# A change to a kernel

A Trainium2 kernel in Tile for eight cores. Each change is traced through the code before it is run; then its result is given, and at the end why.

## The inputs

From the reference program:

~~~python
kernel_name = 'mk_seq_postln_d1_jaxref_r8_ce12b5'
_drawn_inputs = setup_float32
def setup_float32(seed: int=0):
    np.random.seed(seed)
    _w = jnp.asarray
    def _L0_attn_setup():
        import jax, jax.numpy as jnp
        import numpy as np
        LN_EPS = 1e-05
        DENOM_EPS = 1e-06
        NUM_HEADS = 16
        def _layer_norm(x, gamma, beta):
            mu = jnp.mean(x, axis=-1, keepdims=True)
            var = jnp.mean(jnp.square(x - mu), axis=-1, keepdims=True)
            return (x - mu) * jax.lax.rsqrt(var + LN_EPS) * gamma + beta
        key = jax.random.key(0)
        k1, k2, k3 = jax.random.split(key, 3)
        B, L, D = (4, 512, 128)
        x = jax.random.normal(k1, (B, L, D), dtype=jnp.float32)
        gamma = jnp.ones((D,), dtype=jnp.float32)
        beta = jnp.zeros((D,), dtype=jnp.float32)
        Wqkv = jax.random.normal(k2, (D, 3 * D), dtype=jnp.float32) / np.sqrt(D)
        Wout = jax.random.normal(k3, (D, D), dtype=jnp.float32) / np.sqrt(D)
        return {'x': x, 'gamma': gamma, 'beta': beta, 'Wqkv': Wqkv, 'Wout': Wout}
    _L0_attn_in = _L0_attn_setup()
    def _L0_ffn_setup():
        import jax, jax.numpy as jnp
        import numpy as np
        B, S, D, E, F = (2, 256, 128, 14, 256)
        key = jax.random.key(0)
        k = jax.random.split(key, 4)
        h = jax.random.normal(k[0], (B, S, D), dtype=jnp.float32)
        router_w = jax.random.normal(k[1], (D, E), dtype=jnp.float32) * 0.02
        w1 = jax.random.uniform(k[2], (E, D, F), dtype=jnp.float32, minval=-1.0, maxval=1.0) * float(np.sqrt(6.0 / D))
        w2 = jax.random.uniform(k[3], (E, F, D), dtype=jnp.float32, minval=-1.0, maxval=1.0) * float(np.sqrt(6.0 / F))
        b1 = jnp.zeros((E, F), dtype=jnp.float32)
        b2 = jnp.zeros((E, D), dtype=jnp.float32)
        return {'h': h, 'router_w': router_w, 'w1': w1, 'b1': b1, 'w2': w2, 'b2': b2}
    _L0_ffn_in = _L0_ffn_setup()
    _d = {'L0_attn_x': _L0_attn_in['x'], 'L0_attn_gamma': _L0_attn_in['gamma'], 'L0_attn_beta': _L0_attn_in['beta'], 'L0_attn_Wqkv': _L0_attn_in['Wqkv'], 'L0_attn_Wout': _L0_attn_in['Wout'], 'L0_ffn_router_w': _L0_ffn_in['router_w'], 'L0_ffn_w1': _L0_ffn_in['w1'], 'L0_ffn_b1': _L0_ffn_in['b1'], 'L0_ffn_w2': _L0_ffn_in['w2'], 'L0_ffn_b2': _L0_ffn_in['b2']}
    _x0 = _d['L0_attn_x']
    _d['L0_attn_x'] = jax.random.normal(jax.random.fold_in(jax.random.key(0), 1), (2, 1024, 128), dtype=_x0.dtype)
    del _x0
    return _d
def setup_float32(seed=0):
    import zlib
    import numpy as np
    out = dict(_drawn_inputs(seed))
    spreads = {'L0_attn_gamma': (1.0, 0.6),
     'L0_attn_beta': (0.0, 0.1),
     'L0_ffn_b1': (0.0, 0.784),
     'L0_ffn_b2': (0.0, 0.769)}
    factors = {}
    for name, (base, spread) in spreads.items():
        noise = np.random.default_rng([zlib.crc32(name.encode()), seed]).standard_normal(out[name].shape)
        drawn = base * np.exp(spread * noise) if base else spread * noise
        out[name] = jnp.asarray(drawn.astype(out[name].dtype))
    for name, factor in factors.items():
        out[name] = (out[name] * factor).astype(out[name].dtype)
    return out
def setup_inputs():
    return {k: jnp.asarray(v).astype(jnp.bfloat16) for k, v in setup_float32(0).items()}
~~~

## The kernel

This version passes the check below.

~~~python
from contextlib import ExitStack
from concourse import mybir, bass
from concourse.libnrt import logical_to_physical_core_id, get_dma_mask_from_physical, PhysicalAddress
ACT = mybir.ActivationFunctionType
ALU = mybir.AluOpType
X = mybir.AxisListType.X
bf = mybir.dt.bfloat16
f32 = mybir.dt.float32
E, F, D, H, HD = 14, 256, 128, 16, 8
L = D - 1
W = (12, 1, 1, 0, 0, 1, 0, 10, 2)
def input_shard_spec():
    return {"L0_attn_x": ("core_a", ("core_b", "hbm"), None)}
def kernel(tc, ins, outs):
    nc = tc.nc
    x = ins["L0_attn_x"][:, :, :]
    gamma = ins["L0_attn_gamma"][:]
    beta = ins["L0_attn_beta"][:]
    wqkv = ins["L0_attn_Wqkv"][:, :]
    wout = ins["L0_attn_Wout"][:, :]
    wr = ins["L0_ffn_router_w"][:, :]
    w1 = ins["L0_ffn_w1"][:, :, :]
    b1 = ins["L0_ffn_b1"][:, :]
    w2 = ins["L0_ffn_w2"][:, :, :]
    b2 = ins["L0_ffn_b2"][:, :]
    out = outs[0][:, :, :]
    stack = ExitStack()
    G = [list(range(8))]
    V, S, T, GP = nc.vector, nc.scalar, nc.tensor, nc.gpsimd
    with (
        tc.sbuf_pool(name="sb", bufs=1) as P,
        tc.sbuf_pool(name="hidp", bufs=10) as HP,
        tc.psum_pool(name="ps", bufs=1) as PS,
        tc.manual_schedule(),
    ):
        def sb(shape, dt, name):
            return P.tile(shape, dt, name=name)
        def bank(b, name, n=128, dt=f32):
            return PS.tile([128, n], dt, name=name, offset=2048 * b)
        xb = sb([128, 2, D], bf, "xb")
        wq_s = sb([128, 3 * D], bf, "wq_s")
        wg = sb([128, 3 * D], bf, "wg")
        gam = sb([128, 1], bf, "gam")
        bet = sb([128, 1], bf, "bet")
        wo_s = sb([128, D], bf, "wo_s")
        w1raw = sb([128, E, F], bf, "w1raw")
        w1p = sb([128, E, F], bf, "w1p")
        w2s = sb([128, E, 2, D], bf, "w2s")
        wr_s = sb([128, E], bf, "wr_s")
        b2_s = sb([128, D], bf, "b2_s")
        GP.memset(b2_s[:], 0.0)
        nc.sync.dma_start(out=xb[:, 0, :], in_=x[0, 0:128, :])
        S.dma_start(out=xb[:, 1, :], in_=x[0, 128:256, :])
        nc.sync.dma_start(out=gam[:], in_=gamma.unsqueeze(1), allow_slow_non_contiguous=True)
        nc.sync.dma_start(out=wq_s[:], in_=wqkv)
        nc.sync.dma_start(out=bet[:], in_=beta.unsqueeze(1), allow_slow_non_contiguous=True)
        S.preload_act_table_set("natural_log_exp_and_others")
        def load_w1(a, b):
            nc.sync.dma_start(out=w1raw[:, a:b, :], in_=w1[a:b].rearrange("e d f -> d e f"))
        load_w1(0, 4)
        load_w1(4, 8)
        nc.sync.dma_start(out=wo_s[:], in_=wout)
        nc.sync.dma_start(out=wr_s[:], in_=wr)
        load_w1(8, E)
        nc.sync.dma_start(out=w1p[L:D, :, :], in_=b1.unsqueeze(0))
        nc.sync.dma_start(out=b2_s[0:E, :], in_=b2)
        ident = sb([128, 128], bf, "ident")
        GP.memset(ident[:], 0.0)
        GP.affine_select(out=ident[:], in_=ident[:], compare_op=ALU.not_equal, fill=1.0, base=0,
                         pattern=[[-1, 128]], channel_multiplier=1)
        m16 = sb([128, H], f32, "m16")
        GP.memset(m16[:], 1.0)
        GP.affine_select(out=m16[:], in_=m16[:], compare_op=ALU.is_ge, fill=0.0, base=0,
                         pattern=[[-HD, H]], channel_multiplier=1)
        GP.affine_select(out=m16[:], in_=m16[:], compare_op=ALU.is_ge, fill=0.0, base=HD - 1,
                         pattern=[[HD, H]], channel_multiplier=-1)
        cm = sb([128, 128], bf, "cm")
        GP.affine_select(out=cm[:], in_=ident[:], compare_op=ALU.not_equal, fill=-1.0, base=-L,
                         pattern=[[0, 128]], channel_multiplier=1)
        GP.affine_select(out=cm[:], in_=cm[:], compare_op=ALU.not_equal, fill=0.0, base=-2 * L,
                         pattern=[[1, 128]], channel_multiplier=1)
        dmy = sb([128, 256], bf, "dmy")
        V.memset(dmy[:], 0.0)
        pd = bank(5, "pd", 256)
        def warm(n):
            for _ in range(n):
                T.matmul(pd[:], lhsT=dmy[:, 0:128], rhs=dmy[:], start=True, stop=True)
        ones = sb([1, 256], bf, "ones")
        V.memset(ones[:], 1.0)
        neg1 = sb([128, 1], f32, "neg1")
        V.memset(neg1[:], -1.0)
        epsln = sb([128, 1], f32, "epsln")
        V.memset(epsln[:], 1e-5)
        epsd = sb([128, 1], f32, "epsd")
        V.memset(epsd[:], 1e-6)
        va = [sb([128, H, HD + 1], bf, f"va{j}") for j in range(2)]
        yT = [sb([128, 128], bf, f"yT{j}") for j in range(2)]
        for j in range(2):
            V.memset(va[j][:, :, HD:HD + 1], 1.0)
            V.memset(yT[j][96:128, :], 1.0)
        ident2 = sb([128, 128], bf, "ident2")
        V.tensor_scalar(out=ident2[:], in0=ident[:], scalar1=2.0, scalar2=None, op0=ALU.mult)
        vpid = V.partition_id()
        spid = nc.sync.partition_id()
        GP.tensor_tensor(out=wg[:], in0=wq_s[:], in1=gam[:].to_broadcast([128, 3 * D]), op=ALU.mult)
        pT = [bank(6 + j, f"pT{j}", 128, bf) for j in range(2)]
        pv = [bank(j, f"pv{j}") for j in range(2)]
        pk = [bank(2 + j, f"pk{j}") for j in range(2)]
        pq = bank(4, "pq", 256)
        for j in range(2):
            T.matmul(pk[j][:], lhsT=ones[:, 0:128], rhs=ones[:, 0:128], start=True, stop=False)
        T.matmul(pq[:], lhsT=ones[:, 0:128], rhs=ones[:], start=True, stop=False)
        warm(W[0])
        st1 = sb([128, 2, 6], f32, "st1")
        mv1 = sb([128, 2, 2], f32, "mv1")
        rs1 = sb([128, 2], f32, "rs1")
        for j in range(2):
            V.bn_stats(out=st1[:, j, :], in_=xb[:, j, :])
            V.bn_aggr(out=mv1[:, j, :], in_=st1[:, j, :])
            S.activation(out=rs1[:, j:j + 1], in_=mv1[:, j, 1:2], func=ACT.Ln, bias=epsln[:])
            S.activation(out=rs1[:, j:j + 1], in_=rs1[:, j:j + 1], func=ACT.Exp, scale=-0.5)
        zed = sb([128, 1024], bf, "zed")
        GP.memset(zed[:], 0.0)
        gat = [nc.dram_tensor(f"gat{j}", [8, 128, 128], bf) for j in range(2)]
        pio = sb([128, 1], f32, "pio")
        GP.iota(pio[:], pattern=[[0, 1]], base=0, channel_multiplier=1, allow_small_or_imprecise_dtypes=True)
        xh = [sb([128, D], bf, f"xh{j}") for j in range(2)]
        xnT = [sb([128, 128], bf, f"xnT{j}") for j in range(2)]
        for j in range(2):
            V.tensor_scalar(out=xh[j][:], in0=xb[:, j, :], scalar1=mv1[:, j, 0:1], scalar2=rs1[:, j:j + 1],
                            op0=ALU.subtract, op1=ALU.mult)
            T.transpose(pT[j][:], xh[j][:], ident[:])
            T.matmul(pk[j][:], lhsT=bet[:].to_broadcast([128, 128]), rhs=wq_s[:, D:2 * D], start=False, stop=False)
            T.matmul(pv[j][:], lhsT=bet[:].to_broadcast([128, 128]), rhs=wq_s[:, 2 * D:3 * D], start=True, stop=False)
        for j in range(2):
            V.tensor_copy(xnT[j][:], pT[j][:])
        for j in range(2):
            T.matmul(pk[j][:], lhsT=xnT[j][:], rhs=wg[:, D:2 * D], start=False, stop=True)
            T.matmul(pv[j][:], lhsT=xnT[j][:], rhs=wg[:, 2 * D:3 * D], start=False, stop=True)
        T.matmul(pq[:], lhsT=wq_s[:, 0:D], rhs=bet[:].to_broadcast([128, 256]), start=False, stop=False)
        for j in range(2):
            T.matmul(pq[:, j * 128:(j + 1) * 128], lhsT=wg[:, 0:D], rhs=xnT[j][:], start=False, stop=(j == 1))
        pws = {}
        def center(h, b):
            pws[h] = bank(b, f"pw{h}", 512)
            T.matmul(pws[h][:], lhsT=cm[:], rhs=w1raw[:, 2 * h:2 * h + 2, :].rearrange("p e f -> p (e f)"), start=True, stop=True)
        def center_out(eng, h):
            o, i = w1p[0:L, 2 * h:2 * h + 2, :], pws[h][0:L, :].rearrange("p (e f) -> p e f", e=2)
            if eng is S:
                S.activation(out=o, in_=i, func=ACT.Copy)
            else:
                V.tensor_copy(o, i)
        ek = [sb([128, D], bf, f"ek{j}") for j in range(2)]
        ks = [sb([128, D], bf, f"ks{j}") for j in range(2)]
        def vh(j):
            return pv[j][:].rearrange("p (h e) -> p h e", h=H)
        S.activation(out=ek[0][:], in_=pk[0][:], func=ACT.Exp, bias=neg1[:])
        S.activation(out=ek[1][:], in_=pk[1][:], func=ACT.Exp, bias=neg1[:])
        S.activation(out=va[1][:, :, 0:HD], in_=vh(1), func=ACT.Copy)
        V.tensor_copy(va[0][:, :, 0:HD], vh(0))
        for j in range(2):
            V.scalar_tensor_tensor(out=ks[j][:], in0=ek[j][:], scalar=1.0, in1=pk[j][:], op0=ALU.min, op1=ALU.max)
        center(0, 6)
        center(1, 7)
        pkk = bank(2, "pkk", 36)
        for j in range(2):
            for g in range(4):
                T.matmul(pkk[32 * g:32 * g + 32, :], lhsT=ks[j][:, 32 * g:32 * g + 32], rhs=va[j][:, 4 * g:4 * g + 4, :],
                         start=(j == 0), stop=(j == 1))
        center(2, 0)
        center(3, 1)
        kvc = sb([128, 36], bf, "kvc")
        V.tensor_copy(kvc[:], pkk[:])
        kva = sb([128, 8, 4, 9], bf, "kva")
        with tc.collective(replica_groups=G, shared_outs=[kva[:]], sems=1) as cc:
            inc = cc.remote_dma_broadcast_einops(kva[:].rearrange("p r a e -> p r (a e)"), kvc[:],
                                                 remote_sem=cc.sems[0], repeat="R p f -> S p R f")
            cc.wait_inc(cc.sems[0], inc, acquire=[kva[:]])
        V.memset(w2s[0:1, :, 0, 0:1], 0.0)
        nc.sync.dma_start(out=w2s[:, 0:7], in_=w2[0:7].rearrange("e (p c) d -> p e c d", c=2))
        nc.sync.dma_start(out=w2s[:, 7:14], in_=w2[7:14].rearrange("e (p c) d -> p e c d", c=2))
        for j in range(2):
            nc.sync.dma_start(out=gat[j][:, :, :].flatten().rearrange("(p f) -> p f", p=128), in_=zed[:])
        iob = sb([128, E, 128], bf, "iob")
        GP.iota(iob[:], pattern=[[1, E], [0, 128]], base=0, channel_multiplier=0, allow_small_or_imprecise_dtypes=True)
        eq = sb([128, 256], bf, "eq")
        qT = sb([128, 256], bf, "qT")
        S.activation(out=eq[:], in_=pq[:], func=ACT.Exp, bias=neg1[:])
        center_out(S, 0)
        V.scalar_tensor_tensor(out=qT[:], in0=eq[:], scalar=1.0, in1=pq[:], op0=ALU.min, op1=ALU.max)
        center_out(V, 1)
        center_out(S, 2)
        center_out(S, 3)
        pwr = bank(3, "pwr", E)
        T.matmul(pwr[:], lhsT=cm[:], rhs=wr_s[:], start=True, stop=True)
        center(4, 6)
        center_out(S, 4)
        center(5, 7)
        center(6, 2)
        wrh = sb([128, E], bf, "wrh")
        wrl = sb([128, E], bf, "wrl")
        warm(W[5])
        kvs = sb([128, 4, 9], f32, "kvs")
        mine = kva[:, bass.ds((vpid // 4) * 4, 4)].rearrange("p r a e -> p a e r")
        ksbd = sb([128, 4, 4, HD], bf, "ksbd")
        kvbd = sb([128, 4, 4, HD], bf, "kvbd")
        m44 = m16[:].rearrange("p (g a) -> p g a", g=4).unsqueeze(3).to_broadcast([128, 4, 4, HD])
        V.tensor_reduce(out=kvs[:, :, HD:HD + 1], in_=mine[:, :, HD:HD + 1, :], axis=X, op=ALU.add)
        V.tensor_tensor(out=ksbd[:], in0=kvs[:, :, HD:HD + 1].unsqueeze(1).to_broadcast([128, 4, 4, HD]), in1=m44, op=ALU.mult)
        V.tensor_reduce(out=kvs[:, :, 0:HD], in_=mine[:, :, 0:HD, :], axis=X, op=ALU.add)
        V.tensor_copy(wrh[:], pwr[:])
        V.tensor_tensor(out=kvbd[:], in0=kvs[:, :, 0:HD].unsqueeze(1).to_broadcast([128, 4, 4, HD]), in1=m44, op=ALU.mult)
        pden = bank(4, "pden", 256)
        T.matmul(pden[:], lhsT=ksbd[:].rearrange("p g a e -> p (g a e)"), rhs=qT[:], start=True, stop=True)
        center_out(V, 5)
        pr = [bank(j, f"pr{j}") for j in range(2)]
        for j in range(2):
            T.matmul(pr[j][:], lhsT=ident2[:], rhs=xb[:, j, :], start=True, stop=False)
        pnum = bank(6, "pnum", 256)
        T.matmul(pnum[:], lhsT=kvbd[:].rearrange("p g a e -> p (g a e)"), rhs=qT[:], start=True, stop=True)
        warm(W[6])
        lden = sb([128, 256], f32, "lden")
        rden = sb([128, 256], f32, "rden")
        attT = sb([128, 256], bf, "attT")
        cj = [slice(0, 128), slice(128, 256)]
        st2 = sb([128, 2, 6], f32, "st2")
        mv2 = sb([128, 2, 2], f32, "mv2")
        rs2 = sb([128, 2], f32, "rs2")
        for j in range(2):
            S.activation(out=lden[:, cj[j]], in_=pden[:, cj[j]], func=ACT.Ln, bias=epsd[:])
        for j in range(2):
            S.activation(out=rden[:, cj[j]], in_=lden[:, cj[j]], func=ACT.Exp, scale=-1.0)
        for j in range(2):
            V.tensor_tensor(out=attT[:, cj[j]], in0=pnum[:, cj[j]], in1=rden[:, cj[j]], op=ALU.mult)
            T.matmul(pr[j][:], lhsT=attT[:, cj[j]], rhs=wo_s[:], start=False, stop=True)
        center_out(S, 6)
        warm(W[7])
        ya = [sb([128, D], bf, f"ya{j}") for j in range(2)]
        pU = [bank(2 + 2 * j, f"pU{j}", 128, bf) for j in range(2)]
        V.bn_stats(out=st2[:, 0, :], in_=pr[0][:])
        V.tensor_tensor(out=wrl[:], in0=pwr[:], in1=wrh[:], op=ALU.subtract)
        V.bn_aggr(out=mv2[:, 0, :], in_=st2[:, 0, :])
        V.bn_stats(out=st2[:, 1, :], in_=pr[1][:])
        V.bn_aggr(out=mv2[:, 1, :], in_=st2[:, 1, :])
        for j in range(2):
            S.activation(out=rs2[:, j:j + 1], in_=mv2[:, j, 1:2], func=ACT.Ln, bias=epsln[:])
            S.activation(out=rs2[:, j:j + 1], in_=rs2[:, j:j + 1], func=ACT.Exp, scale=-0.5)
        S.preload_act_table_set("gelu_and_others")
        def y_scale(j):
            V.tensor_scalar(out=ya[j][:], in0=pr[j][:], scalar1=mv2[:, j, 0:1], scalar2=rs2[:, j:j + 1],
                            op0=ALU.subtract, op1=ALU.mult)
            T.transpose(pU[j][:], ya[j][:], ident[:])
        def y_out(j):
            V.tensor_copy(yT[j][0:L, :], pU[j][0:L, :])
        plog = [bank(3 + 2 * j, f"plog{j}", E) for j in range(2)]
        mx8 = sb([128, 2, 8], f32, "mx8")
        ix8 = sb([128, 2, 8], mybir.dt.uint32, "ix8")
        ixb = sb([128, 2], bf, "ixb")
        lg = sb([128, 2, E], f32, "lg")
        th = sb([128, 2, E], f32, "th")
        dn = sb([128, 2, E], f32, "dn")
        pp = sb([128, 2], f32, "pp")
        ixT = sb([128, 256], bf, "ixT")
        ohT = [sb([128, 128], bf, f"ohT{j}") for j in range(2)]
        mk = sb([128, E, 256], bf, "mk")
        GR = [(0, 0, 2), (0, 2, 4), (0, 6, 4), (0, 10, 4), (1, 0, 4), (1, 4, 4), (1, 8, 4), (1, 12, 2)]
        SLOT = [6, 0, 6, 4, 0, 6, 4, 0]
        POOL = (1, 3)
        NG = len(GR)
        phs, hids = {}, {}
        def logits(j):
            T.matmul(plog[j][:], lhsT=yT[j][:], rhs=wrh[:], start=True, stop=False)
            T.matmul(plog[j][:], lhsT=yT[j][:], rhs=wrl[:], start=False, stop=True)
        def up(g):
            j, a, n = GR[g]
            ph = PS.tile([128, 4, 2, 128], f32, name=f"ph{g}", offset=2048 * SLOT[g])
            for k in range(n):
                for c in range(2):
                    T.matmul(ph[:, k, c, :], lhsT=w1p[:, a + k, c::2], rhs=yT[j][:],
                             start=(k % 2 == 0 and c == 0), stop=(k % 2 == 1 and c == 1))
            phs[g] = ph
        def max_idx(j):
            V.max_index(out=ix8[:, j, :], in_max=mx8[:, j, :], in_values=plog[j][:])
        def index_T(j):
            pix = bank(4 - 2 * j, f"pix{j}")
            T.matmul(pix[:], lhsT=ixb[:, j:j + 1].to_broadcast([128, 128]), rhs=ident[:], start=True, stop=True)
            return pix
        def gelu(g):
            j, a, n = GR[g]
            hid = HP.tile([128, 4, 2, 128], bf, name="hid", tag="hid")
            S.activation(out=hid[:, 0:n], in_=phs[g][:, 0:n], func=ACT.Gelu)
            hids[g] = hid
        def mask_tile(j, a, n):
            c = slice(128 * j, 128 * j + 128)
            V.tensor_tensor(out=mk[:, a:a + n, c], in0=ixT[:, c].unsqueeze(1).to_broadcast([128, n, 128]),
                            in1=iob[:, a:a + n, :], op=ALU.is_equal)
        def mask_both(a, b):
            for e in range(a, b):
                V.tensor_scalar(out=mk[:, e, :], in0=ixT[:], scalar1=float(e), scalar2=None, op0=ALU.is_equal)
        def mult(g):
            j, a, n = GR[g]
            eng, step = (GP, 2) if g in POOL else (V, n)
            hm = []
            for k in range(0, n, step):
                t = HP.tile([128, 4, 2, 128], bf, name="hm", tag="hm")
                eng.tensor_tensor(
                    out=t[:, 0:step], in0=hids[g][:, k:k + step],
                    in1=mk[:, a + k:a + k + step, 128 * j:128 * j + 128].unsqueeze(2).to_broadcast([128, step, 2, 128]), op=ALU.mult)
                hm += [t[:, i] for i in range(step)]
            return hm
        def down(g, hm, k0=0, k1=4):
            j, a, n = GR[g]
            for k in range(k0, min(n, k1)):
                for c in range(2):
                    T.matmul(po[j][:], lhsT=hm[k][:, c, :], rhs=w2s[:, a + k, c, :],
                             start=(g in (0, 4) and k == 0 and c == 0), stop=((g, k, c) in ((3, 3, 1), (7, 1, 1))))
        def onehot_T(j):
            GP.tensor_scalar(out=ohT[j][:], in0=ixT[:, 128 * j:128 * j + 128], scalar1=pio[:], scalar2=None, op0=ALU.is_equal)
        st3 = sb([128, 2, 6], f32, "st3")
        mv3 = sb([128, 2, 2], f32, "mv3")
        rs3 = sb([128, 2], f32, "rs3")
        ep3 = sb([128, 2], f32, "ep3")
        res = [sb([128, D], bf, f"res{j}") for j in range(2)]
        yp = [sb([128, D], bf, f"yp{j}") for j in range(2)]
        def bias_mm(j):
            T.matmul(po[j][:], lhsT=ohT[j][:], rhs=b2_s[:], start=False, stop=False)
        def residual_mm(j):
            T.matmul(po[j][:], lhsT=ident[:], rhs=yp[j][:], start=False, stop=False)
        def final_stats(j):
            V.bn_stats(out=st3[:, j, :], in_=po[j][:])
            V.bn_aggr(out=mv3[:, j, :], in_=st3[:, j, :])
        def final_scale(j):
            V.tensor_scalar(out=res[j][:], in0=po[j][:], scalar1=mv3[:, j, 0:1], scalar2=rs3[:, j:j + 1],
                            op0=ALU.subtract, op1=ALU.mult)
        def gather(cc):
            for arm in tc.SwitchCoreId([mybir.EngineType.Pool], n=128):
                r = arm.logical % 8
                dst = logical_to_physical_core_id(arm.logical - r, arm.node_id_4)
                pa = PhysicalAddress.from_phys(dst, node_id=arm.node_id_4)
                if r != 0:
                    msk = get_dma_mask_from_physical(int(arm) % 128, dst)
                    for j in range(2):
                        cc.remote_dma(gat[j][r, :, :], res[j][:], remote_sem=cc.sems[j], pid=pa.pnc,
                                      routing_id=pa.rid, dma_engine_mask=msk)
                else:
                    tot = 0
                    for s in range(1, 8):
                        sp = logical_to_physical_core_id(arm.logical + s, arm.node_id_4)
                        tot += bin(get_dma_mask_from_physical(sp, dst)).count("1")
                    for j in range(2):
                        cc.wait_inc(cc.sems[j], tot, acquire=[gat[j][:, :, :]])
        cc = stack.enter_context(tc.collective(replica_groups=G, shared_outs=[gat[0][:, :, :], gat[1][:, :, :]], sems=2))
        cc.wait_entry_barrier(synchronizes=[gat[0][:, :, :], gat[1][:, :, :]])
        y_scale(0)
        warm(W[8])
        y_scale(1)
        y_out(0)
        y_out(1)
        logits(0)
        up(0)
        logits(1)
        up(1)
        gelu(0)
        gelu(1)
        def max_val(j):
            V.max(out=mx8[:, j, :], in_=plog[j][:])
        def diff(j):
            V.tensor_scalar(out=lg[:, j, :], in0=plog[j][:], scalar1=mx8[:, j, 0:1], scalar2=None, op0=ALU.subtract)
        def index_col(j):
            V.tensor_copy(ixb[:, j:j + 1], ix8[:, j, 0:1])
        max_val(0)
        max_idx(0)
        max_val(1)
        index_col(0)
        max_idx(1)
        diff(0)
        index_col(1)
        diff(1)
        pix0 = index_T(0)
        V.tensor_copy(ixT[:, 0:128], pix0[:])
        pix1 = index_T(1)
        V.tensor_copy(ixT[:, 128:256], pix1[:])
        mask_tile(0, 0, 6)
        onehot_T(0)
        up(2)
        up(3)
        gelu(2)
        S.activation(out=th[:], in_=lg[:], func=ACT.Tanh, scale=0.5)
        po = [bank(3, "po0"), bank(2, "po1")]
        mask_both(6, 7)
        hm0 = mult(0)
        hm1 = mult(1)
        up(4)
        down(0, hm0)
        mask_both(7, 9)
        V.tensor_scalar(out=dn[:], in0=th[:], scalar1=-1.0, scalar2=1.0, op0=ALU.mult, op1=ALU.add)
        mask_both(9, 11)
        V.reciprocal(out=dn[:], in_=dn[:])
        mask_both(11, 13)
        V.tensor_reduce(out=pp[:], in_=dn[:], axis=X, op=ALU.add)
        mask_both(13, E)
        gelu(3)
        up(5)
        hm2 = mult(2)
        V.tensor_scalar(out=pp[:], in0=pp[:], scalar1=2.0, scalar2=-float(E), op0=ALU.mult, op1=ALU.add)
        hm3 = mult(3)
        gelu(4)
        down(1, hm1, 0, 2)
        up(6)
        mask_tile(1, 0, 6)
        gelu(5)
        down(1, hm1, 2, 4)
        down(2, hm2)
        up(7)
        bias_mm(0)
        V.tensor_scalar(out=yp[0][:], in0=ya[0][:], scalar1=pp[:, 0:1], scalar2=None, op0=ALU.mult)
        GP.tensor_scalar(out=yp[1][:], in0=ya[1][:], scalar1=pp[:, 1:2], scalar2=None, op0=ALU.mult)
        hm4 = mult(4)
        down(3, hm3, 0, 2)
        residual_mm(0)
        onehot_T(1)
        GP.tensor_tensor(out=ep3[:], in0=pp[:], in1=pp[:], op=ALU.mult)
        GP.tensor_scalar(out=ep3[:], in0=ep3[:], scalar1=1e-5, scalar2=None, op0=ALU.mult)
        down(4, hm4)
        gelu(6)
        hm5 = mult(5)
        gelu(7)
        S.preload_act_table_set("natural_log_exp_and_others")
        hm6 = mult(6)
        hm7 = mult(7)
        down(3, hm3, 2, 4)
        down(5, hm5)
        residual_mm(1)
        down(6, hm6)
        bias_mm(1)
        down(7, hm7)
        def rstd3(j):
            S.activation(out=rs3[:, j:j + 1], in_=mv3[:, j, 1:2], func=ACT.Ln, bias=ep3[:, j:j + 1])
            S.activation(out=rs3[:, j:j + 1], in_=rs3[:, j:j + 1], func=ACT.Exp, scale=-0.5)
        final_stats(0)
        rstd3(0)
        final_stats(1)
        rstd3(1)
        for j in range(2):
            final_scale(j)
        gather(cc)
        ov = out.rearrange("b (s j q) d -> j (b s) (q d)", s=4, j=2)
        with tc.If(spid == 0):
            for j in range(2):
                nc.sync.dma_start(out=out[0, j * 128:(j + 1) * 128, :], in_=res[j][:])
            for j in range(2):
                nc.sync.dma_start(out=ov[j, 1:8], in_=gat[j][1:8, :, :].rearrange("r q d -> r (q d)"))
        stack.close()
~~~

## The check

Each version is built for the chip and then run in the instruction-level simulator with its race detector on. The run must end, and the outputs must be finite and agree with the reference within bounds. A version can fail by a data race, a semaphore race, a deadlock, NaN or inf, wrong values, a read of memory that it has not written, or a refusal by the build. The simulator fills memory that was never written with NaN and refuses most reads of bytes that still belong to an earlier tile. Tile gives a tile its slot at its first write; tiles of one tag take their slots in the order in which the code first writes them, while other ready work may be reordered; a deadlock over slots is found when the kernel is built. The race detector takes semaphore waits and drains, with what follows from them, as order. Queue order serves between TensorE's matmuls and transposes, except in the row-tile case below; on another engine it does not order a compute instruction's write after an earlier compute instruction's read, whatever the distance. It also counts as data races, when nothing orders them, two engines on one PSUM bank and 32-partition quadrant, reads included; two matmuls from different row tiles of one tiling mode into one bank and quadrant; and two Pool instructions in which different Q7 cores both read or both write the same 16 partitions, the cores being counted from each operand's start partition. A wait on an engine's compute instruction covers its earlier compute instructions. Most reads of SBUF or PSUM bytes last written under another tensor's name are refused, padding included.

## Change 1, to the kernel above

~~~diff
--- before.py
+++ after.py
@@ -8,7 +8,7 @@
 f32 = mybir.dt.float32
 E, F, D, H, HD = 14, 256, 128, 16, 8
 L = D - 1
-W = (12, 1, 1, 0, 0, 1, 0, 10, 2)
+W = (11, 1, 1, 0, 0, 1, 0, 10, 2)
 def input_shard_spec():
     return {"L0_attn_x": ("core_a", ("core_b", "hbm"), None)}
 def kernel(tc, ins, outs):
@@ -50,9 +50,9 @@
         b2_s = sb([128, D], bf, "b2_s")
         GP.memset(b2_s[:], 0.0)
         nc.sync.dma_start(out=xb[:, 0, :], in_=x[0, 0:128, :])
-        S.dma_start(out=xb[:, 1, :], in_=x[0, 128:256, :])
+        nc.sync.dma_start(out=xb[:, 1, :], in_=x[0, 128:256, :])
+        S.dma_start(out=wq_s[:], in_=wqkv)
         nc.sync.dma_start(out=gam[:], in_=gamma.unsqueeze(1), allow_slow_non_contiguous=True)
-        nc.sync.dma_start(out=wq_s[:], in_=wqkv)
         nc.sync.dma_start(out=bet[:], in_=beta.unsqueeze(1), allow_slow_non_contiguous=True)
         S.preload_act_table_set("natural_log_exp_and_others")
         def load_w1(a, b):
@@ -122,21 +122,28 @@
         zed = sb([128, 1024], bf, "zed")
         GP.memset(zed[:], 0.0)
         gat = [nc.dram_tensor(f"gat{j}", [8, 128, 128], bf) for j in range(2)]
-        pio = sb([128, 1], f32, "pio")
+        pio = sb([128, 1], bf, "pio")
         GP.iota(pio[:], pattern=[[0, 1]], base=0, channel_multiplier=1, allow_small_or_imprecise_dtypes=True)
         xh = [sb([128, D], bf, f"xh{j}") for j in range(2)]
         xnT = [sb([128, 128], bf, f"xnT{j}") for j in range(2)]
+        def beta_mm(j, kv):
+            p, c = (pk, D) if kv == "k" else (pv, 2 * D)
+            T.matmul(p[j][:], lhsT=bet[:].to_broadcast([128, 128]), rhs=wq_s[:, c:c + D], start=(kv == "v"), stop=False)
         for j in range(2):
             V.tensor_scalar(out=xh[j][:], in0=xb[:, j, :], scalar1=mv1[:, j, 0:1], scalar2=rs1[:, j:j + 1],
                             op0=ALU.subtract, op1=ALU.mult)
             T.transpose(pT[j][:], xh[j][:], ident[:])
-            T.matmul(pk[j][:], lhsT=bet[:].to_broadcast([128, 128]), rhs=wq_s[:, D:2 * D], start=False, stop=False)
-            T.matmul(pv[j][:], lhsT=bet[:].to_broadcast([128, 128]), rhs=wq_s[:, 2 * D:3 * D], start=True, stop=False)
+            if j == 0:
+                beta_mm(0, "k")
+                beta_mm(0, "v")
+                beta_mm(1, "k")
         for j in range(2):
             V.tensor_copy(xnT[j][:], pT[j][:])
         for j in range(2):
             T.matmul(pk[j][:], lhsT=xnT[j][:], rhs=wg[:, D:2 * D], start=False, stop=True)
             T.matmul(pv[j][:], lhsT=xnT[j][:], rhs=wg[:, 2 * D:3 * D], start=False, stop=True)
+            if j == 0:
+                beta_mm(1, "v")
         T.matmul(pq[:], lhsT=wq_s[:, 0:D], rhs=bet[:].to_broadcast([128, 256]), start=False, stop=False)
         for j in range(2):
             T.matmul(pq[:, j * 128:(j + 1) * 128], lhsT=wg[:, 0:D], rhs=xnT[j][:], start=False, stop=(j == 1))
@@ -263,20 +270,20 @@
         ixT = sb([128, 256], bf, "ixT")
         ohT = [sb([128, 128], bf, f"ohT{j}") for j in range(2)]
         mk = sb([128, E, 256], bf, "mk")
-        GR = [(0, 0, 2), (0, 2, 4), (0, 6, 4), (0, 10, 4), (1, 0, 4), (1, 4, 4), (1, 8, 4), (1, 12, 2)]
-        SLOT = [6, 0, 6, 4, 0, 6, 4, 0]
+        GR = [(0, 0, 2), (0, 2, 4), (0, 6, 4), (0, 10, 4), (1, 0, 4), (1, 4, 2), (1, 6, 2), (1, 8, 2), (1, 10, 2), (1, 12, 2)]
+        SLOT = [6, 0, 6, 4, 0, 6, 7, 4, 5, 0]
+        PRE = (6, 7, 8, 9)
         POOL = (1, 3)
-        NG = len(GR)
-        phs, hids = {}, {}
+        phs, hids, yms = {}, {}, {}
         def logits(j):
             T.matmul(plog[j][:], lhsT=yT[j][:], rhs=wrh[:], start=True, stop=False)
             T.matmul(plog[j][:], lhsT=yT[j][:], rhs=wrl[:], start=False, stop=True)
         def up(g):
             j, a, n = GR[g]
-            ph = PS.tile([128, 4, 2, 128], f32, name=f"ph{g}", offset=2048 * SLOT[g])
+            ph = PS.tile([128, n, 2, 128], f32, name=f"ph{g}", offset=2048 * SLOT[g])
             for k in range(n):
                 for c in range(2):
-                    T.matmul(ph[:, k, c, :], lhsT=w1p[:, a + k, c::2], rhs=yT[j][:],
+                    T.matmul(ph[:, k, c, :], lhsT=w1p[:, a + k, c::2], rhs=yms[g][:, k, :] if g in PRE else yT[j][:],
                              start=(k % 2 == 0 and c == 0), stop=(k % 2 == 1 and c == 1))
             phs[g] = ph
         def max_idx(j):
@@ -288,8 +295,13 @@
         def gelu(g):
             j, a, n = GR[g]
             hid = HP.tile([128, 4, 2, 128], bf, name="hid", tag="hid")
-            S.activation(out=hid[:, 0:n], in_=phs[g][:, 0:n], func=ACT.Gelu)
+            S.activation(out=hid[:, 0:n], in_=phs[g][:], func=ACT.Gelu)
             hids[g] = hid
+        def premask(g):
+            j, a, n = GR[g]
+            yms[g] = sb([128, n, 128], bf, f"ym{g}")
+            V.tensor_tensor(out=yms[g][:], in0=mk[:, a:a + n, 128 * j:128 * j + 128],
+                            in1=yT[j][:].unsqueeze(1).to_broadcast([128, n, 128]), op=ALU.mult)
         def mask_tile(j, a, n):
             c = slice(128 * j, 128 * j + 128)
             V.tensor_tensor(out=mk[:, a:a + n, c], in0=ixT[:, c].unsqueeze(1).to_broadcast([128, n, 128]),
@@ -308,14 +320,16 @@
                     in1=mk[:, a + k:a + k + step, 128 * j:128 * j + 128].unsqueeze(2).to_broadcast([128, step, 2, 128]), op=ALU.mult)
                 hm += [t[:, i] for i in range(step)]
             return hm
-        def down(g, hm, k0=0, k1=4):
+        def down(g, hm=None, k0=0, k1=4):
             j, a, n = GR[g]
+            if hm is None:
+                hm = [hids[g][:, k] for k in range(n)]
             for k in range(k0, min(n, k1)):
                 for c in range(2):
                     T.matmul(po[j][:], lhsT=hm[k][:, c, :], rhs=w2s[:, a + k, c, :],
-                             start=(g in (0, 4) and k == 0 and c == 0), stop=((g, k, c) in ((3, 3, 1), (7, 1, 1))))
+                             start=(g in (0, 4) and k == 0 and c == 0), stop=((g, k, c) in ((3, 3, 1), (9, 1, 1))))
         def onehot_T(j):
-            GP.tensor_scalar(out=ohT[j][:], in0=ixT[:, 128 * j:128 * j + 128], scalar1=pio[:], scalar2=None, op0=ALU.is_equal)
+            GP.tensor_tensor(out=ohT[j][:], in0=ixT[:, 128 * j:128 * j + 128], in1=pio[:].to_broadcast([128, 128]), op=ALU.is_equal)
         st3 = sb([128, 2, 6], f32, "st3")
         mv3 = sb([128, 2, 2], f32, "mv3")
         rs3 = sb([128, 2], f32, "rs3")
@@ -387,53 +401,60 @@
         gelu(2)
         S.activation(out=th[:], in_=lg[:], func=ACT.Tanh, scale=0.5)
         po = [bank(3, "po0"), bank(2, "po1")]
-        mask_both(6, 7)
+        hm1 = mult(1)
+        mask_both(6, 8)
         hm0 = mult(0)
-        hm1 = mult(1)
+        premask(6)
+        mask_both(8, 9)
+        V.tensor_scalar(out=dn[:], in0=th[:], scalar1=-1.0, scalar2=1.0, op0=ALU.mult, op1=ALU.add)
+        mask_both(9, 10)
         up(4)
         down(0, hm0)
-        mask_both(7, 9)
-        V.tensor_scalar(out=dn[:], in0=th[:], scalar1=-1.0, scalar2=1.0, op0=ALU.mult, op1=ALU.add)
-        mask_both(9, 11)
+        up(5)
+        up(6)
+        gelu(3)
+        hm2 = mult(2)
+        down(1, hm1, 0, 2)
+        down(2, hm2)
         V.reciprocal(out=dn[:], in_=dn[:])
-        mask_both(11, 13)
+        premask(7)
+        mask_both(10, 12)
         V.tensor_reduce(out=pp[:], in_=dn[:], axis=X, op=ALU.add)
-        mask_both(13, E)
-        gelu(3)
-        up(5)
-        hm2 = mult(2)
-        V.tensor_scalar(out=pp[:], in0=pp[:], scalar1=2.0, scalar2=-float(E), op0=ALU.mult, op1=ALU.add)
+        mask_both(12, E)
         hm3 = mult(3)
         gelu(4)
-        down(1, hm1, 0, 2)
-        up(6)
+        up(7)
+        premask(8)
+        premask(9)
+        V.tensor_scalar(out=pp[:], in0=pp[:], scalar1=2.0, scalar2=-float(E), op0=ALU.mult, op1=ALU.add)
         mask_tile(1, 0, 6)
+        down(1, hm1, 2, 4)
+        up(8)
         gelu(5)
-        down(1, hm1, 2, 4)
-        down(2, hm2)
-        up(7)
+        up(9)
+        V.tensor_scalar(out=yp[0][:], in0=ya[0][:], scalar1=pp[:, 0:1], scalar2=None, op0=ALU.mult)
         bias_mm(0)
-        V.tensor_scalar(out=yp[0][:], in0=ya[0][:], scalar1=pp[:, 0:1], scalar2=None, op0=ALU.mult)
-        GP.tensor_scalar(out=yp[1][:], in0=ya[1][:], scalar1=pp[:, 1:2], scalar2=None, op0=ALU.mult)
         hm4 = mult(4)
+        gelu(6)
+        residual_mm(0)
+        down(4, hm4)
+        hm5 = mult(5)
         down(3, hm3, 0, 2)
-        residual_mm(0)
+        GP.tensor_tensor(out=yp[1][:], in0=ya[1][:], in1=pp[:, 1:2].to_broadcast([128, 128]), op=ALU.mult)
         onehot_T(1)
         GP.tensor_tensor(out=ep3[:], in0=pp[:], in1=pp[:], op=ALU.mult)
         GP.tensor_scalar(out=ep3[:], in0=ep3[:], scalar1=1e-5, scalar2=None, op0=ALU.mult)
-        down(4, hm4)
-        gelu(6)
-        hm5 = mult(5)
-        gelu(7)
+        down(5, hm5)
+        for g in range(7, 10):
+            gelu(g)
         S.preload_act_table_set("natural_log_exp_and_others")
-        hm6 = mult(6)
-        hm7 = mult(7)
+        down(6)
+        down(7)
         down(3, hm3, 2, 4)
-        down(5, hm5)
+        down(8)
         residual_mm(1)
-        down(6, hm6)
         bias_mm(1)
-        down(7, hm7)
+        down(9)
         def rstd3(j):
             S.activation(out=rs3[:, j:j + 1], in_=mv3[:, j, 1:2], func=ACT.Ln, bias=ep3[:, j:j + 1])
             S.activation(out=rs3[:, j:j + 1], in_=rs3[:, j:j + 1], func=ACT.Exp, scale=-0.5)
~~~

### Trace

1. Hunks in order.
   - `W[0]` goes from 12 to 11: one fewer `warm` matmul into `pd`, bank 5.
   - Loads: `xb[:, 1, :]` moves to the sync queue and `wq_s` to the scalar queue.
   - `pio` becomes bf16. `beta_mm` reorders the beta matmuls over `pk` (banks 2, 3) and `pv` (banks 0, 1).
   - `GR` gets ten groups, with new `SLOT`, `PRE` and `yms`. `NG` goes.
   - `ph` is sized by `n`. `up` may take `yms[g]` as its moving operand.
   - `gelu` reads all of `phs[g]`. `premask` is new.
   - `down` may read `hids[g]` directly, and the stop moves to group 9.
   - `onehot_T` and `yp[1]` become Pool `tensor_tensor`.
   - The MoE tail is reordered over tags `hid` and `hm`, `mk`, `po` and the `ph` banks.

2. Loads and warm-up. `wq_s` is still written whole by one DMA, before `GP.tensor_tensor(out=wg[:], in0=wq_s[:], ...)` and the beta matmuls in program order. Tile makes the wait from the tile access, whichever queue issues. The two `xb` DMAs write disjoint middle indices. `dmy` is zero and `pd` is never read, so 11 against 12 changes no value.

3. Beta matmuls: does any start flag wipe a partial sum?
   - `pk[j]` is opened by the `ones` matmul with `start=True, stop=False`; `beta_mm(0,"k")` and `beta_mm(1,"k")` use start=False.
   - `pv[0]` is opened by `beta_mm(0,"v")` in the first loop and closed by the `xnT[0]` matmul.
   - `pv[1]` is opened by `beta_mm(1,"v")` at the end of trip j=0 of the third loop. Its `xnT[1]` matmul comes in trip j=1, with start=False.
   - A start flag clears the written-bits of its own bank only, and the four tiles lie in banks 0 to 3. Slices `c:c+D` are D:2D and 2D:3D, as before. The sums are the same.

4. PSUM plan. `[128, n, 2, 128]` f32 takes n·1024 bytes per partition: 2048 for n=2 (one bank), 4096 for n=4 (two banks).
   - g0 takes bank 6; g1 0-1; g2 6-7; g3 4-5; g4 0-1.
   - g5 takes bank 6; g6 7; g7 4; g8 5; g9 0.
   - `po` holds banks 3 and 2 throughout; no `ph` touches them.
   - `ph0` used to cover bank 7 too; now `ph2` is the first to take it, after `pw5`, whose reader `center_out(V, 5)` is far earlier.

   Each live tile has banks of its own, so `gelu(5)` on bank 6 beside `up` writes in bank 7, 4, 5 or 0 is no collision.

5. Is every earlier tenant read before its bank is retaken?
   - `up(4)` follows `gelu(1)`. `up(5)` and `up(6)` follow `gelu(2)`.
   - `up(7)` and `up(8)` follow `gelu(3)`, the sole reader of `ph3`. `up(9)` follows `gelu(4)`, the sole reader of `ph4`.
   - `up(3)` takes bank 4 after the copy of `pix0`, and bank 5 after `diff(1)`.
   - `po[0]` is first written in `down(0, hm0)`, after all reads of `plog0`; `po[1]` in `down(4, hm4)`, after the `ixT` copy of `pix1`.

   Every release precedes the claim in program order.

6. Start flags inside a group. For n=2 the (k,c) order is (0,0) start, (0,1), (1,0), (1,1) stop: 128 columns each, one bank. The first clears the bank's bits, and the rest find their columns clear and overwrite, as the Trainium skill's PSUM page describes. For n=4, k=2 starts the second bank. All columns are written before `gelu` reads `phs[g][:]`.

7. Masks before readers, written ranges of `mk`.
   - `mask_tile(0,0,6)` covers experts 0-5 for j=0. `mult(1)` reads 2-5 and `mult(0)` reads 0-1: covered.
   - `mask_both(6, 8)` precedes `premask(6)`, which reads 6-7 in columns 128:256.
   - (8,9) and (9,10) precede `mult(2)` (6-9) and `premask(7)` (8-9).
   - (10,12) and (12,E) precede `mult(3)` (10-13), `premask(8)` (10-11) and `premask(9)` (12-13).
   - `mask_tile(1, 0, 6)` precedes `mult(4)` (0-3) and `mult(5)` (4-5).

   No mask is read before it is written, and no written region has an earlier reader to overrun.

8. Does premasking keep the mathematics? For a selected token the mask is 1, so `yms` equals `yT`, row 127 included. That row is 1 (`V.memset(yT[j][96:128, :], 1.0)`, and `y_out` writes rows 0:127), so bias row `w1p[L:D]` is added. For an unselected token the whole column is 0, bias contribution included, so the pre-activation is 0. Gelu(0) is 0, which equals masking afterwards. The Trainium skill gives ±0 a per-function special result; Gelu's own value is 0. Products with 0 and 1 are exact in bf16.

9. `premask` shapes: output and `mk` slice `[128, 2, 128]`; `yT[1][:].unsqueeze(1).to_broadcast([128, 2, 128])`. Both SBUF inputs start at partition 0, so the Vector quadrant hazard does not arise. Each `ym{g}` is named apart and written whole before `up(g)` reads `yms[g][:, k, :]`. `up(6)` to `up(9)` all follow their `premask`. The growth is 4 × 512 bytes per partition, small.

10. Tags with `bufs=10`. `hid`: ten `gelu` calls, ten slots, no reuse. `hm`: groups 0, 2, 4, 5 give one tile each and Pool groups 1, 3 give two each, 8 in all. `mult(1)` before `mult(0)` changes only which slot each gets. No slot wait can deadlock.

11. Queue cycles under the manual schedule.
    - Tensor: up2, up3, up4, down0, up5, up6, down1a, down2, up7, down1b, up8, up9, bias0, residual0, down4, down3a, down5, down6, down7, down3b, down8, residual1, bias1, down9.
    - Scalar: gelu 2, tanh, gelu 3 to 9.
    - Pool: onehot0, mult1, mult3, yp1, onehot1, ep3.

    Each dependency points backward in the source: `residual_mm(0)` after `yp[0]`, `down(5)` after `mult(5)`, `down(6..9)` after their `gelu`, `residual_mm(1)` after `yp[1]`, `mult(4)` after `gelu(4)`. In-order queues following one acyclic order do not deadlock.

12. Accumulation in `po`. `po[0]`: start at down0 (k=0, c=0), then down1a, down2, down1b, bias0, residual0, down3a, and down3b stopping at (3,3,1). `po[1]`: start at down4, then down5, 6, 7, 8, residual1, bias1, and down9 stopping at (9,1,1). Experts for j=1 are 0-3, 4-5, 6-7, 8-9, 10-11, 12-13: each once. In `down` with no `hm`, `hids[g][:, k]` is `[128, 2, 128]`, indexed `[:, c, :]`; `gelu` wrote `0:n`, with n=2. Written bytes only.

13. Pool operands. `pio` in bf16 holds 0 to 127, all exact, and the iota carries the imprecise-dtype permission that `iob` also has. `is_equal` compares bf16 with bf16, both in SBUF. Could mixed dtypes in `yp[1]` (bf16 by f32) be refused? Pool operands convert and the ordinary elementwise path computes in fp32, and neither operand is PSUM; the Trainium skill states no equal-dtype rule for this form, so a small doubt remains. The broadcast form `[128, 1]` to width is the one `wg` uses on Pool. All start at partition 0, so each Q7 core keeps its own 16 partitions. `yp[1]` equals ya·pp as before.

14. Readers of `pp`. `yp[0]`, `yp[1]` and `ep3` all follow the in-place `pp` scaling by 2 and -E. The reduce and reciprocal of `dn` keep their order. `NG` has no remaining use in the printed code.

15. Weighing. No certain fault appears. The riskiest new access is `up(6)` reading `yms[6]` into bank 7 while `ph5` sits in bank 6; `premask(6)` and `gelu(2)`, both earlier in the source, close it. What is left is operand legality of the Pool `tensor_tensor` forms. The forecast is a pass.

Verdict before the run: it passes the check (chance of passing: 87 in 100).

### Result

The version was refused by the build.

~~~text
AssertionError: tensor_tensor on nc.gpsimd: is_equal with in0 dt.bfloat16, in1 dt.bfloat16 and out dt.bfloat16 has no Pool-engine datapath: with a floating-point out the Pool engine runs only pow, or add, subtract and mult on floating-point inputs (neuron-cc: NCC_IBIR766 "the Pool engine only supports pow/add/subtract/mult for float TensorTensor", or NCC_IXCG966 / NCC_IXCG083 when in0 is a 32- or 64-bit integer); use nc.vector.tensor_tensor
~~~

## Why change 1 failed

Another version passed the same check. Against the failing version:

~~~diff
--- before.py
+++ after.py
@@ -122,7 +122,7 @@
         zed = sb([128, 1024], bf, "zed")
         GP.memset(zed[:], 0.0)
         gat = [nc.dram_tensor(f"gat{j}", [8, 128, 128], bf) for j in range(2)]
-        pio = sb([128, 1], bf, "pio")
+        pio = sb([128, 1], f32, "pio")
         GP.iota(pio[:], pattern=[[0, 1]], base=0, channel_multiplier=1, allow_small_or_imprecise_dtypes=True)
         xh = [sb([128, D], bf, f"xh{j}") for j in range(2)]
         xnT = [sb([128, 128], bf, f"xnT{j}") for j in range(2)]
@@ -329,7 +329,7 @@
                     T.matmul(po[j][:], lhsT=hm[k][:, c, :], rhs=w2s[:, a + k, c, :],
                              start=(g in (0, 4) and k == 0 and c == 0), stop=((g, k, c) in ((3, 3, 1), (9, 1, 1))))
         def onehot_T(j):
-            GP.tensor_tensor(out=ohT[j][:], in0=ixT[:, 128 * j:128 * j + 128], in1=pio[:].to_broadcast([128, 128]), op=ALU.is_equal)
+            GP.tensor_scalar(out=ohT[j][:], in0=ixT[:, 128 * j:128 * j + 128], scalar1=pio[:], scalar2=None, op0=ALU.is_equal)
         st3 = sb([128, 2, 6], f32, "st3")
         mv3 = sb([128, 2, 2], f32, "mv3")
         rs3 = sb([128, 2], f32, "rs3")
~~~

The refusal comes from `onehot_T`, which change 1 rewrote as `GP.tensor_tensor(out=ohT[j][:], in0=ixT[:, 128 * j:128 * j + 128], in1=pio[:].to_broadcast([128, 128]), op=ALU.is_equal)`. The message states the deciding rule: with a floating-point out, the Pool engine's `tensor_tensor` runs only pow, or add, subtract and mult on floating-point inputs. `ixT`, `pio` (turned bf16 by the same change) and `ohT` are all bf16, as the message prints, and `is_equal` is not among those operations. The first call reached is `onehot_T(0)`, straight after `mask_tile(0, 0, 6)`; the assertion fires there while the kernel is being built. The other new Pool form, `yp[1]` by `pp[:, 1:2].to_broadcast([128, 128])`, uses `ALU.mult` and stays in the passing version.

The repair restores `GP.tensor_scalar(..., scalar1=pio[:], ..., op0=ALU.is_equal)`, so the comparison no longer goes through `tensor_tensor`; that line cures the fault. `pio` returns to f32 with it, as in the first passing kernel. The message names the operation together with a floating-point out, so the dtype of `pio` alone would likely not have removed the refusal (not run).

On a chip. The build refuses this version, so no program exists and nothing reaches a chip.

The trace in hindsight. Step 13 went wrong. It stood at the faulty line and wrote "`is_equal` compares bf16 with bf16, both in SBUF", then checked dtype mixing, memory, the broadcast form and start partitions, but not the operation. That the Pool engine has this operation in `tensor_tensor` form was assumed. Its residual doubt went to `yp[1]`, whose `mult` of bf16 by f32 is allowed. Its precedent, the `wg` line, is also a `mult`, so it supports the broadcast and says nothing of the comparison.

The printed code gave a warning: every other Pool `tensor_tensor` (`wg`, `mult`, `ep3`, `yp[1]`) multiplies, while `is_equal` between two tensors, in `mask_tile`, runs on `V`. That pattern does not prove the rule, which the message supplies.

Step 15 narrowed the remaining risk to Pool `tensor_tensor` legality, the right place, yet still forecast a pass. Step 11's Tensor list omits `up(0)` and `up(1)`, which precede the stretch it lists and do not affect this result.

To carry over. When a change turns a Pool `tensor_scalar` into `tensor_tensor`, check the ALU operation itself against what Pool supports for that form and output dtype: with a floating-point out, the message allows only pow, add, subtract and mult.
